# A change to a kernel

A Trainium2 kernel in raw Bass. Each change is traced through the code before it is run; then its result is given, and at the end why.

## The inputs

From the reference program:

~~~python
kernel_name = 'mk_macaron_d1_jaxref_r8_6f883d'
~~~

The reference program's inputs, by name, type and shape:

~~~text
L0_attn_x: float32 [8, 512, 128]
L0_attn_W_dq: float32 [64, 128]
L0_attn_W_uq: float32 [128, 64]
L0_attn_W_dkv: float32 [64, 128]
L0_attn_W_uk: float32 [128, 64]
L0_attn_W_uv: float32 [128, 64]
L0_attn_W_o: float32 [128, 128]
L0_ffn_wqkv: float32 [2, 128, 1536]
L0_ffn_q_scale: float32 [2, 64]
L0_ffn_k_scale: float32 [2, 64]
L0_ffn_wo: float32 [2, 512, 128]
L0_ffn_ln_g: float32 [2, 128]
L0_ffn_ln_b: float32 [2, 128]
L0_ffn_w1: float32 [2, 128, 682]
L0_ffn_b1: float32 [2, 682]
L0_ffn_w2: float32 [2, 341, 128]
L0_ffn_b2: float32 [2, 128]
~~~

## The kernel

This version passes the check below. Parts that the changes do not touch are left out, as marked.

~~~python
from contextlib import ExitStack
import numpy as np
import concourse.bass as bass
from concourse import mybir
F32 = mybir.dt.float32
F32R = mybir.dt.float32r
BF16 = mybir.dt.bfloat16
ALU = mybir.AluOpType
ACT = mybir.ActivationFunctionType
AX_X = mybir.AxisListType.X
P = 128
W = 64
NH, DH = 8, 64
NG, DG = 16, 8
EPS = 1e-5
BIG = -1e30
LG = 4
RS2 = 16
def shape_constants(T):
# ... lines 20 to 28 left out
    rope = np.concatenate([np.tile((tab * k).T, (4, 1)) for tab, k in (
        (c * s, 8 * up), (sn * s, 8 * up), (c / s, up), (sn / s, up))], 1).astype(np.float32)
    row = np.arange(P)[:, None]
    par, key = row // W, row % W
    tok = np.arange(T)[None, :]
    win, i = tok // W, tok % W
    own = (win % 2 == par) & (key <= i)
# ... lines 36 to 48 stand in the diff
    DEPTH, HID = w2.shape[0], w2.shape[1]
    NT = T // P
    NB = B
    NS = NB * NT
# ... lines 53 to 55 left out
    HCS = [HC, HC, HID - 2 * HC]
    CH = NH * DH // P
    GROUPS = NG // LG
    top = ExitStack()
    with top:
        stack = [top]
        phase = [0]
        def sb(name, shape, dt=F32):
            return stack[-1].enter_context(nc.sbuf_tensor(f"{name}_{phase[0]}", shape, dt))
        sems = {}
        def sem(name, kind="setup"):
            if (kind, name) not in sems:
                sems[kind, name] = top.enter_context(nc.semaphore(f"{name}_{kind}"))
            return sems[kind, name]
# ... lines 70 to 82 stand in the diff
        causalb = sb("causalb", [P, P], BF16)
        causaltb = sb("causaltb", [P, P], BF16)
# ... lines 85 to 95 left out
        mhalf = sb("mhalf", [P, NT])
        X = sb("X", [P, NS, P])
# ... lines 98 to 104 stand in the diff
            engines = (nc.sync, nc.tensor, nc.scalar, nc.vector, nc.gpsimd)
            for n, s in enumerate(used):
                engines[n % len(engines)].sem_clear(s)
            nc.all_engine_barrier()
        with ExitStack() as scope:
# ... lines 110 to 113 left out
            keT = sb("keT", [QL, P]); ve = sb("ve", [QL, P])
            b1row = sb("b1row", [2 * DEPTH, HID]); rows = sb("rows", [14, P])
# ... lines 116 to 125 stand in the diff
            columns = sem("columns"); high = sem("high"); kept = sem("kept"); folded = sem("folded")
            LOADS = [0]
            def halves(w, l, c, split):
                part = w[:, l, c * 4 * DH:(c + 1) * 4 * DH]
# ... lines 130 to 132 left out
            with nc.Block() as block:
                @block.sync
                def _(sp):
                    def load(dst, src):
                        sp.dma_start(dst, src).then_inc(loaded, 16)
                        LOADS[0] += 16
                    o = 4 * T
# ... lines 140 to 147 stand in the diff
                    load(wqkv_raw[:, :, :], wqkv.rearrange("l p n -> p l n"))
                    load(w1_s[:, :, :], w1.rearrange("l p n -> p l n"))
                    for l in range(DEPTH):
                        load(wo_s[:, l, :, :], wo[l].rearrange("(c p) n -> p c n", p=P))
# ... lines 152 to 155 left out
                    load(rows[2:4, :], ln_b)
                    load(rows[4:6, :], b2)
                    for n, scale in ((6, q_scale), (10, k_scale)):
                        for l in range(DEPTH):
# ... lines 160 to 167 stand in the diff
                def _(pool):
# ... lines 169 to 176 stand in the diff
                            nc.gpsimd.tensor_tensor(halves(wqkv_l, l, c, True).bitcast(F32R), halves(wqkv_raw, l, c, False),
                                                    halves(wqkv_h, l, c, True), ALU.subtract)
                        nc.gpsimd.tensor_tensor(wqkv_l[:, l, 2 * NH * DH:].bitcast(F32R), wqkv_raw[:, l, 2 * NH * DH:],
                                                wqkv_h[:, l, 2 * NH * DH:], ALU.subtract)
                    pool.wait_ge(high, 2)
                    nc.gpsimd.tensor_tensor(w1_l[:, :, :].bitcast(F32R), w1_s[:, :, :], w1_h[:, :, :], ALU.subtract)
                @block.scalar
                def _(act):
# ... lines 185 to 189 left out
                    last.then_inc(high, 1)
                    act.wait_ge(folded, DEPTH)
                    nc.scalar.activation(w1_h[:, :, :].bitcast(F32R), w1_s[:, :, :], ACT.Copy).then_inc(high, 1)
# ... lines 193 to 223 left out
                def _(dve):
# ... lines 225 to 229 left out
                    nc.vector.tensor_copy(place[:, :], selc[:, LG:LG + 16])
                    nc.vector.tensor_copy(identb[:, :], ident)
                    dve.wait_ge(mm, 3)
                    nc.vector.tensor_copy(cols[:, :], BK[7][:, 0:14]).then_inc(columns, 1)
# ... lines 234 to 248 stand in the diff
                    dve.wait_ge(columns, 2)
                    for l in range(DEPTH):
# ... lines 251 to 254 left out
                        nc.vector.tensor_scalar(w1_s[:, l, :], w1_s[:, l, :], cols[:, l:l + 1], None, ALU.mult).then_inc(folded, 1)
# ... lines 256 to 258 left out
        def norm_stats(dve, S, s):
            nc.vector.bn_stats(stats[:, s % NT, :], X[:, s, :]).then_inc(S["st"], 1)
            dve.wait_ge(S["st"], 2 * s + 1)
            nc.vector.bn_aggr(mv[:, s, :], stats[:, s % NT, :]).then_inc(S["st"], 1)
            if s % NT == NT - 1:
                dve.wait_ge(S["st"], 2 * s + 2)
                nc.vector.tensor_scalar(rstd[:, s - NT + 1:s + 1], mv[:, s - NT + 1:s + 1, 1], EPS, None,
                                        ALU.add).then_inc(S["nvar_ok"], 1)
        def norm_rstd(pool, S, b):
            sl = slice(b * NT, (b + 1) * NT)
            pool.wait_ge(S["nvar_ok"], b + 1)
            nc.gpsimd.tensor_tensor(rstd[:, sl], rstd[:, sl], mhalf[:, 0:NT], ALU.pow).then_inc(S["nrstd_ok"], 1)
        def norm_apply(dve, S, s, dst):
            dve.wait_ge(S["nrstd_ok"], s // NT + 1)
            nc.vector.tensor_scalar(dst, X[:, s, :], mv[:, s, 0:1], rstd[:, s:s + 1],
                                    ALU.subtract, ALU.mult).then_inc(S["u_ok"], 1)
        def ffn_phase(load, store, used):
            with ExitStack() as scope:
                stack.append(scope)
                Z = sb("Z", [P, NB, T + 1])
                U = sb("U", [P, NT, P])
# ... lines 280 to 286 left out
                RN = sb("RN", [P, T])
# ... lines 288 to 305 left out
                S = {n: sem(n, "ffn") for n in (
# ... lines 307 to 310 left out
                x_in = [sem(f"x_in{b}", "ffn") for b in range(NB)]
# ... lines 312 to 315 left out
                with nc.Block() as block:
                    @block.sync
                    def _(sp):
# ... lines 319 to 322 left out
                        for last_use in used:
                            sp.sem_clear(last_use)
                        def norms(u):
                            sp.wait_ge(S["nw_ok"], u + 1)
                            if u >= 1:
                                sp.wait_ge(S["nr_ok"], 4 * u)
                            for m in range(4):
                                for i in range(4):
                                    src = RN[32 * m + 8 * i:32 * m + 8 * i + 1, :]
                                    sp.dma_start(RB[32 * i:32 * i + 32, m, :], src.unsqueeze(1).broadcast_to([1, 32, T])).then_inc(S[f"r_in{m}"], 16)
                        def values(u):
                            sp.wait_ge(S["ve_ok"], 4 * (u + 1))
                            sp.dma_start(V1[0:W, :, :], V0[0:W, :, :]).then_inc(S["v1_ok"], 16)
                            sp.dma_start(V1[W:P, 1:NT, :], V0[W:P, 0:NT - 1, :]).then_inc(S["v1_ok"], 16)
                        def sums(u, g):
                            n = 2 * u + g
                            sp.wait_ge(S["dl_ok"], n + 1)
                            sp.dma_start(sums_d[n % 2], DR[0:P:32, :]).then_inc(S["d_out"], 16)
                            sp.wait_ge(S["d_out"], 16 * (n + 1))
                            if u >= 1:
                                sp.wait_ge(S["wo_in"], u)
                            for e in range(2):
                                src = sums_d[n % 2].rearrange("(j e) n -> e j n", e=2)[e]
                                sp.dma_start(OT[W * e:W * e + W, 2 * g:2 * g + 2, :],
                                             src.unsqueeze(0).broadcast_to([W, 2, T])).then_inc(S[("d0_in", "d1_in")[g]], 16)
                        def variances(u):
                            sp.wait_ge(S["vn_ok"], u + 1)
                            sp.dma_start(vars_d[u % 2], RV[0:P:32, :]).then_inc(S["rv_out"], 16)
                            sp.wait_ge(S["rv_out"], 16 * (u + 1))
                            if u >= 1:
                                sp.wait_ge(S["hn_ok"], u)
                            src = vars_d[u % 2].rearrange("(a k) n -> a (k n)", a=1)
                            sp.dma_start(RB2[:, :], src.broadcast_to([P, T])).then_inc(S["rb_in"], 16)
# ... lines 356 to 374 left out
                    def _(pe):
                        readers = [None] * 8
                        def claim(k, name, count):
                            if readers[k]:
                                pe.wait_ge(*readers[k])
                            readers[k] = (S[name], count)
# ... lines 381 to 388 left out
                        def project(u, m):
                            l = u // NB
                            pe.wait_ge(S["htl_ok"], u + 1)
                            claim(4, "na_ok", 4 * u + m + 1)
                            claim(5, "sb_ok", 4 * u + m + 1)
                            g, e = divmod(m, 2)
                            for z in range(2):
                                o = ((e * 2 + g) * 2 + z) * P
                                for k, (w, h) in enumerate(((wqkv_h, HTH), (wqkv_h, HTL), (wqkv_l, HTH))):
                                    last = nc.tensor.matmul(BK[4 + z][:, :], w[:, l, o:o + P].bitcast(F32R), h[:, :].bitcast(F32R),
                                                            start=(k == 0), stop=(k == 2))
                            last.then_inc(S["pr_in"], 1)
                        def values(u, t, k):
                            l = u // NB
                            pe.wait_ge(S["htl_ok"], u + 1)
                            claim(k, "ve_ok", 4 * u + t + 1)
                            for n, (h, w) in enumerate(((HTH, wqkv_h), (HTH, wqkv_l), (HTL, wqkv_h))):
                                last = nc.tensor.matmul(BK[k][:, :], h[:, t * P:(t + 1) * P].bitcast(F32R),
                                                        w[:, l, 2 * NH * DH:3 * NH * DH].bitcast(F32R),
                                                        start=(n == 0), stop=(n == 2))
                            last.then_inc(S["v_in"], 1)
# ... lines 410 to 549 left out
                    def _(act):
                        chain = [0]
                        def link(ins):
                            chain[0] += 1
                            ins.then_inc(S["ach"], 1)
                            act.wait_ge(S["ach"], chain[0])
                        def high(u):
# ... lines 557 to 575 left out
                        def values(u, t, k):
                            act.wait_ge(S["v_in"], 4 * u + t + 1)
                            if u >= 1:
                                act.wait_ge(S["pv_in"], 4 * u)
                            nc.scalar.activation(V0[:, t, :], BK[k][:, :], ACT.Copy).then_inc(S["ve_ok"], 1)
# ... lines 581 to 621 left out
                        def gate(u, c, k):
# ... lines 623 to 625 left out
                            nc.scalar.activation(GL[0:HCS[c], c, :], BK[k][0:HCS[c], :], ACT.Gelu,
                                                 bias=b1_s[0:HCS[c], u // NB, 1, c:c + 1]).then_inc(S["ge_ok"], 1)
# ... lines 628 to 659 left out
                    def _(dve):
                        chain = [0]
                        def link(ins):
                            chain[0] += 1
                            ins.then_inc(S["dch"], 1)
                            dve.wait_ge(S["dch"], chain[0])
# ... lines 666 to 755 left out
                        def outward(u, k):
                            l, b = divmod(u, NB)
                            bias = cols[:, 4 + l:5 + l]
# ... lines 759 to 815 left out
                    def _(pool):
                        nc.gpsimd.memset(Z[W:P, :, 0:1], 0.0).then_inc(S["preset"], 1)
                        pool.wait_ge(S["preset"], 1)
                        nc.gpsimd.memset(V1[W:P, 0, :], 0.0).then_inc(S["preset"], 1)
                        pool.wait_ge(S["preset"], 2)
# ... lines 821 to 823 left out
                        def low(u):
                            pool.wait_ge(S["hth_ok"], u + 1)
                            nc.gpsimd.tensor_tensor(HTL[:, :].bitcast(F32R), Z[:, u % NB, 0:T], HTH[:, :],
                                                    ALU.subtract).then_inc(S["htl_ok"], 1)
                        def rotate(u, m):
                            pool.wait_ge(S["na_ok"], 4 * u + m + 1)
                            pool.wait_ge(S["nb_ok"], 4 * u + m + 1)
                            if u >= 1:
                                pool.wait_ge(S["s_in"], 2 * (u - 1) + m // 2 + 1)
                            nc.gpsimd.tensor_tensor(QK[:, m, 0, :], TP[:, 2, :], TP[:, 1, :], ALU.subtract)
                            nc.gpsimd.tensor_tensor(QK[:, m, 1, :], TP[:, 0, :], TP[:, 3, :], ALU.add).then_inc(S["ad_ok"], 1)
                        def norms(u, m):
                            pool.wait_ge(S["ad_ok"], 4 * u + m + 1)
                            pool.wait_ge(S[f"r_in{m}"], 64 * (u + 1))
                            nc.gpsimd.tensor_tensor(QK[:, m, :, :], QK[:, m, :, :],
                                                    RB[:, m, :].unsqueeze(1).to_broadcast([P, 2, T]),
                                                    ALU.mult).then_inc(S["nr_ok"], 1)
                        def hidden(u):
                            pool.wait_ge(S["s2_ok"], u + 1)
                            pool.wait_ge(S["rb_in"], 16 * (u + 1))
                            nc.gpsimd.tensor_tensor(DC[:, :], DC[:, :], RB2[:, :], ALU.mult).then_inc(S["hn_ok"], 1)
                        def low_hidden(u):
                            pool.wait_ge(S["hnh_ok"], u + 1)
                            nc.gpsimd.tensor_tensor(HNL[:, :].bitcast(F32R), DC[:, :], HNH[:, :],
                                                    ALU.subtract).then_inc(S["hnl_ok"], 1)
# ... lines 849 to 867 left out
        def mla_phase(used):
            with ExitStack() as scope:
                stack.append(scope)
                ALLG = NB * GROUPS
                FILLS = [((3, 0),), ((2, 0), (0, 3 * P)), ((1, 0),)]
                DIAG = [(3 * P, T), (2 * P, T), (P, 2 * P)]
                FILLS_T = [((0, 0),), ((3, 0), (1, P)), ((2, 0),)]
                DIAG_T = [(0, P), (0, 2 * P), (0, P)]
                WIDTH_T = [T, T, 2 * P]
                AT_T = {j: n * T + o for n, fill in enumerate(FILLS_T) for j, o in fill}
                READY = {j: 2 * n + 2 for n, fill in enumerate(FILLS_T) for j, o in fill}
                UN = 2 * len(FILLS)
# ... lines 880 to 888 stand in the diff
                STEPS = ALLU + Y_LAG + 1
                def batch_at(m, at):
                    G, r = divmod(m, UN)
                    b = G // GROUPS + 1
                    return b if b < NB and (G % GROUPS, r) == at else None
                def group_at(m, lag):
                    G, r = divmod(m - lag, UN)
                    return G if r == 0 and 0 <= G < ALLG else None
                def at(m):
                    return m + max(0, m - T_LAG)
# ... lines 899 to 914 stand in the diff
                VL = sb("VL", [P, 2, NT, NG, 32])
                PTL = sb("PTL", [P, 2, LG, 2 * T + 2 * P])
                OTL = sb("OTL", [P, T])
                RL = sb("RL", [P, NT, LG])
# ... lines 919 to 932 stand in the diff
                        def claim(k, name, count):
                            if readers[k]:
                                pe.wait_ge(*readers[k])
                            readers[k] = (S[name], count)
                        def xt(b):
                            pe.wait_ge(S["u_ok"], NT * (b + 1))
                            claim(B_PREP, "xt_ok", b + 1)
                            for t in range(NT):
                                last = pe.transpose(BK[B_PREP][:, t * P:(t + 1) * P], U[:, b % 2, t, :], ident)
                            last.then_inc(S["xt_in"], 1)
                        def values(b):
                            pe.wait_ge(S["xt_ok"], b + 1)
# ... lines 945 to 975 stand in the diff
                            lo, hi = DIAG[f]
                            for e in range(2):
                                nc.tensor.matmul(pair[:, e, lo:hi], identb[:, :],
                                                 causalb[:, :].unsqueeze(1).to_broadcast([P, (hi - lo) // P, P]),
                                                 start=True, stop=False, skip_group_check=True)
                            for i, o in FILLS[f]:
                                N = (i + 1) * P
                                for e in range(2):
                                    rows = slice(32 * (h0 + e), 32 * (h0 + e) + 32)
# ... lines 985 to 988 left out
                            last.then_inc(S["s_in"], 1)
                        def turn_max(G):
                            pe.wait_ge(S["nm_ok"], UN * (G + 1))
# ... lines 992 to 995 left out
                        def scores_t(m):
                            G, r = divmod(m, UN)
                            f, h0 = r // 2, r % 2 * 2
                            if r == 0:
                                pe.wait_ge(S["qc_ok"], G + 1)
# ... lines 1001 to 1007 stand in the diff
                                    rows = slice(32 * (h0 + e), 32 * (h0 + e) + 32)
                                    nc.tensor.matmul(pair[:, e, o:o + N],
# ... lines 1010 to 1015 stand in the diff
                                                        start=False, stop=True, skip_group_check=True)
                            last.then_inc(S["t_in"], 1)
                        def attend(G, j):
                            pe.wait_ge(S["ex_ok"], UN * G + READY[j])
                            if j == 0:
                                pe.wait_ge(S["vl_ok"], G // GROUPS + 1)
                                if G == 0:
                                    pe.wait_ge(S["preset"], 1)
# ... lines 1024 to 1031 left out
                        def turn_out(G):
                            claim(B_O, "y_ok", G + 1)
                            for t in range(NT):
                                last = pe.transpose(BK[B_O][:, t * P:(t + 1) * P], OTL[:, t * P:(t + 1) * P], ident)
# ... lines 1036 to 1044 stand in the diff
                            if r == C_AT and 1 <= G <= ALLG:
# ... lines 1046 to 1057 stand in the diff
                                scores_t(m - T_LAG)
                            for j in PV_LAG:
                                g = group_at(m, PV_LAG[j])
# ... lines 1061 to 1066 left out
                    def _(act):
                        def values(b):
                            act.wait_ge(S["v_in"], b + 1)
                            if b >= 2:
                                act.wait_ge(S["o_in"], GROUPS * (b - 1))
# ... lines 1072 to 1088 stand in the diff
                            act.wait_ge(S["t_in"], m + 1)
                            if r == 0 and G >= 2:
# ... lines 1091 to 1093 left out
                        def turn_out(G):
                            act.wait_ge(S["o_in"], G + 1)
                            if G >= 1:
                                act.wait_ge(S["y_in"], G)
                            nc.scalar.activation(OTL[:, :], BK[B_O][:, :], ACT.Copy).then_inc(S["ot_ok"], 1)
# ... lines 1099 to 1113 stand in the diff
                            if batch_at(m, VL_AT):
                                values(batch_at(m, VL_AT))
# ... lines 1116 to 1125 stand in the diff
                                high_x(batch_at(m, XT_AT))
                    @block.vector
                    def _(dve):
                        chain = [0]
                        def link(ins):
                            chain[0] += 1
                            ins.then_inc(S["dch"], 1)
                            dve.wait_ge(S["dch"], chain[0])
                        def xt(b):
                            dve.wait_ge(S["xt_in"], b + 1)
                            if b >= 2:
                                dve.wait_ge(S["v_in"], b - 1)
                            nc.vector.tensor_copy(XT[:, b % 2, :], BK[B_PREP][:, :]).then_inc(S["xt_ok"], 1)
# ... lines 1139 to 1147 stand in the diff
                            dve.wait_ge(S["s_in"], m + 1)
                            if r == 0 and G < 2:
                                dve.wait_ge(S["nm_zero"], 1)
# ... lines 1151 to 1154 left out
                                                               PAIR[at(m) % RING][:, :, o:o + (i + 1) * P],
                                                               AX_X, ALU.max, negate=True)
# ... lines 1157 to 1163 stand in the diff
                                                    ALU.add).then_inc(S["qc_ok"], 1)
                        def result(G):
# ... lines 1166 to 1170 left out
                            nc.vector.tensor_tensor(Y[:, :, :, :], O[:, :, :, 0:DG],
                                                    RL[:, :, :].unsqueeze(3).to_broadcast([P, NT, LG, DG]),
                                                    ALU.mult).then_inc(S["y_ok"], 1)
                        for t in range(NT):
# ... lines 1175 to 1196 stand in the diff
                                maxima(m)
                            if batch_at(m, XT_AT):
# ... lines 1199 to 1223 stand in the diff
                            xs = X[:, b * NT:(b + 1) * NT, g * LG * DG:(g + 1) * LG * DG]
                            nc.gpsimd.tensor_tensor(xs, xs, Y[:, :, :, :].rearrange("p t h d -> p t (h d)"),
# ... lines 1226 to 1251 stand in the diff
_INS = ["L0_attn_x", "L0_attn_W_dq", "L0_attn_W_uq", "L0_attn_W_dkv", "L0_attn_W_uk", "L0_attn_W_uv", "L0_attn_W_o",
        "L0_ffn_wqkv", "L0_ffn_q_scale", "L0_ffn_k_scale", "L0_ffn_wo", "L0_ffn_ln_g", "L0_ffn_ln_b", "L0_ffn_w1",
# ... lines 1254 to 1273 left out
~~~

## The check

Each version is built for the chip and then run in the instruction-level simulator with its race detector on. The run must end, and the outputs must be finite and agree with the reference within bounds. A version can fail by a data race, a semaphore race, a deadlock, NaN or inf, wrong values, a read of memory that it has not written, or a refusal by the build. The simulator fills memory that was never written with NaN and refuses most reads of bytes that still belong to an earlier tile.

## Change 1, to the kernel above

~~~diff
--- before.py
+++ after.py
@@ -36,13 +36,12 @@
     prev = (win % 2 != par) & (win > 0) & (key >= i)
     band = np.where(own | prev, 0.0, BIG).astype(np.float32)
     causal = np.where(np.arange(P)[None, :] <= np.arange(P)[:, None], 0.0, BIG).astype(np.float32)
-    part = row % 32 // DG
-    split = [part == 2, part == 1, row % 32 == 24]
+    one = [row % 32 == 24]
     hsum = row // 32 == np.arange(32)[None, :] // 8
     cent = np.eye(P) - 1.0 / P
     pick = row // 16 == np.arange(4)[None, :]
     place = row % 16 == np.arange(16)[None, :]
-    return np.concatenate([rope, band, causal, causal.T, np.eye(P)] + split + [hsum, cent, pick, place], 1).astype(np.float32)
+    return np.concatenate([rope, band, causal, causal.T, np.eye(P)] + one + [hsum, cent, pick, place], 1).astype(np.float32)
 def macaron(nc, x, W_dq, W_uq, W_dkv, W_uk, W_uv, W_o, wqkv, q_scale, k_scale, wo, ln_g, ln_b,
             w1, b1, w2, b2, consts, out):
     B, T, C = x.shape
@@ -70,13 +69,11 @@
         PAIR = [top.enter_context(nc.psum_tensor(f"banks{2 * i}", [P, 2, 512], F32)) for i in range(4)]
         BK = [PAIR[i // 2][:, i % 2, :] for i in range(8)]
         tab = sb("tab", [P, 2, 2, T])
-        cst = sb("cst", [P, P + 3 + 32 + P])
+        cst = sb("cst", [P, P + 1 + 32 + P])
         ident = cst[:, 0:P]
-        low_q = cst[:, P:P + 1]
-        low_k = cst[:, P + 1:P + 2]
-        one_row = cst[:, P + 2:P + 3]
-        hsum = cst[:, P + 3:P + 35]
-        cent = cst[:, P + 35:2 * P + 35]
+        one_row = cst[:, P:P + 1]
+        hsum = cst[:, P + 1:P + 33]
+        cent = cst[:, P + 33:2 * P + 33]
         pick = sb("pick", [4 * 16, LG])
         place = sb("place", [4 * 16, 16])
         bandb = sb("bandb", [P, T], BF16)
@@ -98,7 +95,7 @@
         stats = sb("stats", [P, NT, 6])
         mv = sb("mv", [P, NS, 2])
         rstd = sb("rstd", [P, NS])
-        folded_d = nc.dram_tensor("folded_d", (P, 2 * GROUPS * P + P), F32).ap()
+        folded_d = nc.dram_tensor("folded_d", (P, 3 * P), F32).ap()
         sums_d = nc.dram_tensor("sums_d", (2, LG, T), F32).ap()
         vars_d = nc.dram_tensor("vars_d", (2, NT, P), F32).ap()
         def clear_all(used):
@@ -116,10 +113,7 @@
             w1_s = sb("w1_s", [P, DEPTH, 2 * HID])
             masks = sb("masks", [P, T + 2 * P])
             selc = sb("selc", [4 * 16, LG + 16])
-            fold = sb("fold", [P, 2 * GROUPS * P + P])
-            Wq_s = fold[:, 0:GROUPS * P].rearrange("p (h r d) -> p h r d", h=NG, r=4)
-            Wk_s = fold[:, GROUPS * P:2 * GROUPS * P].rearrange("p (h r d) -> p h r d", h=NG, r=4)
-            Wv_s = fold[:, 2 * GROUPS * P:]
+            fold = sb("fold", [P, 3, P])
             b1raw = sb("b1raw", [HC, 3, 2 * DEPTH])
             wqkv_raw = sb("wqkv_raw", [P, DEPTH, 3 * NH * DH])
             loaded = sem("loaded"); preset = sem("preset"); mm = sem("mm"); copied = sem("copied")
@@ -140,8 +134,8 @@
                     load(tab[:, :, :, :].rearrange("p a b t -> p (a b t)"), consts[:, 0:o])
                     load(masks[:, :], consts[:, o:o + T + 2 * P])
                     o += T + 2 * P
-                    load(cst[:, :], consts[:, o:o + 2 * P + 35])
-                    o += 2 * P + 35
+                    load(cst[:, :], consts[:, o:o + 2 * P + 33])
+                    o += 2 * P + 33
                     load(selc[:, :], consts[0:4 * 16, o:o + LG + 16])
                     load(dq[:, :], W_dq); load(uq[:, :], W_uq); load(dkv[:, :], W_dkv)
                     load(uk[:, :], W_uk); load(uv[:, :], W_uv); load(wom[:, :], W_o)
@@ -160,8 +154,7 @@
                             load(rows[n + 2 * l:n + 2 * l + 2, :].rearrange("z (h d) -> z h d", h=4),
                                  scale[l].rearrange("(z d) -> z d", z=2).unsqueeze(1).broadcast_to([2, 4, DH // 2]))
                     sp.wait_ge(copied, 8)
-                    sp.wait_ge(preset, 5)
-                    sp.dma_start(folded_d, fold[:, :]).then_inc(kept, 16)
+                    sp.dma_start(folded_d, fold[:, :, :].rearrange("p s e -> p (s e)")).then_inc(kept, 16)
                     sp.wait_ge(kept, 16)
                 NL = LOADS[0]
                 @block.gpsimd
@@ -169,8 +162,6 @@
                     nc.gpsimd.memset(mean32[:, :], 1.0 / C).then_inc(preset, 1)
                     nc.gpsimd.memset(ones32[:, :], 1.0).then_inc(preset, 1)
                     nc.gpsimd.memset(mhalf[:, :], -0.5).then_inc(preset, 1)
-                    nc.gpsimd.memset(Wq_s[:, :, 3, :], 0.0).then_inc(preset, 1)
-                    nc.gpsimd.memset(Wk_s[:, :, 3, :], 0.0).then_inc(preset, 1)
                     pool.wait_ge(high, 1)
                     for l in range(DEPTH):
                         for c in range(4):
@@ -234,15 +225,12 @@
                     for c in range(3):
                         last = nc.vector.tensor_copy(b1raw[0:HCS[c], c, :], BK[7][0:HCS[c], 16 * (c + 1):16 * (c + 1) + 2 * DEPTH])
                     last.then_inc(columns, 1)
-                    def stacked(bank):
-                        return bank[:, 0:P].rearrange("p (h d) -> p h d", h=NG).unsqueeze(2) \
-                            .to_broadcast([P, NG, 3, DG])
                     for n, (dst, src, factor) in enumerate([
                             (uqT[:, :], BK[0][0:QL, 0:P], 1.0), (woT[:, :], BK[1][:, 0:P], 1.0),
                             (WqT[:, :], BK[3][:, 0:P], 1.0),
-                            (Wq_s[:, :, 0:3, :], stacked(BK[4]), float(DG) ** -0.5),
+                            (fold[:, 0, :], BK[4][:, 0:P], float(DG) ** -0.5),
                             (ve[:, :], BK[5][0:QL, 0:P], 1.0), (keT[:, :], BK[6][0:QL, 0:P], 1.0),
-                            (Wv_s[:, :], BK[0][:, 0:P], 1.0), (Wk_s[:, :, 0:3, :], stacked(BK[1]), 1.0)]):
+                            (fold[:, 2, :], BK[0][:, 0:P], 1.0), (fold[:, 1, :], BK[1][:, 0:P], 1.0)]):
                         dve.wait_ge(mm, [1, 2, 4, 5, 6, 7, 8, 9][n])
                         nc.vector.tensor_scalar(dst, src, factor, None, ALU.mult).then_inc(copied, 1)
                     dve.wait_ge(mm, 10)
@@ -880,9 +868,10 @@
                 ALLU = ALLG * UN
                 RING = 3
                 B_O, B_PREP = 6, 7
-                AHEAD, QRING, KRING = 2, 3, 4
-                C_AT, Q_AT, K_AT = 1, 2, 4
-                XT_AT, XL_AT, V_AT, VL_AT = (AHEAD, 0), (AHEAD, 1), (AHEAD, 5), (AHEAD + 1, 0)
+                QRING, KRING = 3, 4
+                C_AT = 1
+                XT_AT, XL_AT, Q_AT, K_AT, V_AT = (1, 2), (1, 3), (1, 4), (1, 5), (2, 0)
+                QL_AT, KL_AT, VL_AT = (1, 5), (2, 0), (2, 2)
                 T_LAG = UN + 2
                 PV_LAG = {0: T_LAG + 4, 1: T_LAG + 5, 3: T_LAG + 5, 2: T_LAG + 7}
                 YT_LAG, Y_LAG = T_LAG + 8, T_LAG + 9
@@ -899,16 +888,14 @@
                 def at_t(m):
                     return min(m + T_LAG + 1, ALLU) + m
                 U = sb("U", [P, 2, NT, P])
-                fold = sb("fold", [P, 2 * GROUPS * P + P])
-                fold_h = sb("fold_h", [P, 2, GROUPS, P])
-                fold_l = sb("fold_l", [P, 2, GROUPS, P])
-                Wqk_s = fold[:, 0:2 * GROUPS * P].rearrange("p (s g e) -> p s g e", s=2, g=GROUPS)
-                Wv_s = fold[:, 2 * GROUPS * P:]
+                fold = sb("fold", [P, 3, P])
+                fold_h = sb("fold_h", [P, 2, P])
+                fold_l = sb("fold_l", [P, 2, P])
                 XT = sb("XT", [P, 2, T])
                 XTH = sb("XTH", [P, 2, T])
                 XTL = sb("XTL", [P, 2, T])
-                RAW = sb("RAW", [P, 2, T])
-                HI = sb("HI", [P, 2, T])
+                HIGH = sb("HIGH", [P, 2, 2, T])
+                LOW = sb("LOW", [P, 2, 2, T])
                 QS = sb("QS", [P, QRING, T])
                 QC = sb("QC", [P, 2, T])
                 KS = sb("KS", [P, KRING, T])
@@ -919,14 +906,33 @@
                 Y = sb("Y", [P, NT, LG, DG])
                 NM = sb("NM", [P, 2, NT, P])
                 S = {n: sem(n, "mla") for n in (
-                    "preset nm_zero fold_in fh_ok fl_ok xt_in xt_ok xh_ok xl_ok q_in k_in v_in rq_ok rk_ok hi_ok qs_ok ks_ok vl_ok s_in nm_ok "
+                    "preset nm_zero fold_in fh_ok fl_ok xt_in xt_ok xh_ok xl_ok q_in k_in v_in qh_ok kh_ok ql_ok kl_ok rows_ok vl_ok s_in nm_ok "
                     "c_in qc_ok t_in ex_ok o_in ot_ok y_in y_ok x_ok dch st nvar_ok nrstd_ok u_ok").split()}
+                qs_in = [sem(f"qs_in{i}", "mla") for i in range(QRING)]
+                ks_in = [sem(f"ks_in{i}", "mla") for i in range(KRING)]
                 with nc.Block() as block:
                     @block.sync
                     def _(sp):
-                        sp.dma_start(fold[:, :], folded_d).then_inc(S["fold_in"], 16)
+                        sp.dma_start(fold[:, :, :].rearrange("p s e -> p (s e)"), folded_d).then_inc(S["fold_in"], 16)
                         for last_use in used:
                             sp.sem_clear(last_use)
+                        def rows(dst, G, n, arrived, terms):
+                            b, g = divmod(G, GROUPS)
+                            for r, src in enumerate(terms):
+                                for h in range(LG):
+                                    head = (g * LG + h) * DG
+                                    sp.dma_start(dst[32 * h + r * DG:32 * h + (r + 1) * DG, G % n, :],
+                                                 src[head:head + DG, b % 2, :]).then_inc(arrived[G % n], 16)
+                        sp.wait_ge(S["rows_ok"], 1)
+                        for G in range(ALLG):
+                            sp.wait_ge(S["ql_ok"], G // GROUPS + 1)
+                            if G >= QRING:
+                                sp.wait_ge(S["qc_ok"], G - QRING + 1)
+                            rows(QS, G, QRING, qs_in, (HIGH[:, 0, :, :], HIGH[:, 0, :, :], LOW[:, 0, :, :]))
+                            sp.wait_ge(S["kl_ok"], G // GROUPS + 1)
+                            if G >= KRING:
+                                sp.wait_ge(S["t_in"], UN * (G - KRING + 1))
+                            rows(KS, G, KRING, ks_in, (HIGH[:, 1, :, :], LOW[:, 1, :, :], HIGH[:, 1, :, :]))
                     @block.tensor
                     def _(pe):
                         readers = [None] * 8
@@ -945,31 +951,29 @@
                             claim(B_PREP, "vl_ok", b + 1)
                             for t in range(NT):
                                 last = nc.tensor.matmul(BK[B_PREP][:, t * P:(t + 1) * P], XT[:, b % 2, t * P:(t + 1) * P],
-                                                        Wv_s, start=True, stop=True)
+                                                        fold[:, 2, :], start=True, stop=True)
                             last.then_inc(S["v_in"], 1)
-                        def project(G, s):
-                            b, g = divmod(G, GROUPS)
+                        def project(b, s, ready):
+                            pe.wait_ge(S["xl_ok"], b + 1)
+                            if b == 0:
+                                pe.wait_ge(S["fl_ok"], 1)
+                            claim(B_PREP, ready, b + 1)
                             terms = ((fold_h, XTH), (fold_h, XTL), (fold_l, XTH))
                             for n, (w, h) in enumerate(terms):
-                                last = nc.tensor.matmul(BK[B_PREP][:, :], w[:, s, g, :].bitcast(F32R),
+                                last = nc.tensor.matmul(BK[B_PREP][:, :], w[:, s, :].bitcast(F32R),
                                                         h[:, b % 2, :].bitcast(F32R), start=(n == 0), stop=(n == 2))
                             return last
-                        def queries(G):
-                            pe.wait_ge(S["xl_ok"], G // GROUPS + 1)
-                            if G == 0:
-                                pe.wait_ge(S["fl_ok"], 1)
-                            claim(B_PREP, "rq_ok", G + 1)
-                            project(G, 0).then_inc(S["q_in"], 1)
-                        def keys(G):
-                            claim(B_PREP, "rk_ok", G + 1)
-                            project(G, 1).then_inc(S["k_in"], 1)
+                        def queries(b):
+                            project(b, 0, "ql_ok").then_inc(S["q_in"], 1)
+                        def keys(b):
+                            project(b, 1, "kl_ok").then_inc(S["k_in"], 1)
                         place = [0]
                         def scores(m):
                             G, r = divmod(m, UN)
                             f, h0 = r // 2, r % 2 * 2
                             if r == 0:
-                                pe.wait_ge(S["qs_ok"], G + 1)
-                                pe.wait_ge(S["ks_ok"], G + 1)
+                                pe.wait_ge(qs_in[G % QRING], 16 * 3 * LG * (G // QRING + 1))
+                                pe.wait_ge(ks_in[G % KRING], 16 * 3 * LG * (G // KRING + 1))
                             pair = PAIR[place[0] % RING]
                             claim(place[0] % RING, "nm_ok", m + 1)
                             place[0] += 1
@@ -1001,7 +1005,6 @@
                             pair = PAIR[place[0] % RING]
                             claim(place[0] % RING, "ex_ok", m + 1)
                             place[0] += 1
-                            lo, hi = DIAG_T[f]
                             for j, o in FILLS_T[f]:
                                 N = T - j * P
                                 for e in range(2):
@@ -1010,6 +1013,7 @@
                                                      KS[rows, G % KRING, j * P:(j + 1) * P].bitcast(F32R),
                                                      QC[rows, G % 2, j * P:T].bitcast(F32R),
                                                      start=(o == 0), stop=False, skip_group_check=True)
+                            lo, hi = DIAG_T[f]
                             for e in range(2):
                                 last = nc.tensor.matmul(pair[:, e, lo:hi], identb[:, :],
                                                         causaltb[:, :].unsqueeze(1).to_broadcast([P, (hi - lo) // P, P]),
@@ -1036,9 +1040,8 @@
                             last.then_inc(S["y_in"], 1)
                         xt(0)
                         pe.wait_ge(S["fold_in"], 16)
-                        for G in range(AHEAD):
-                            queries(G)
-                            keys(G)
+                        queries(0)
+                        keys(0)
                         values(0)
                         for m in range(STEPS):
                             G, r = divmod(m, UN)
@@ -1046,12 +1049,12 @@
                                 turn_max(G - 1)
                             if batch_at(m, XT_AT):
                                 xt(batch_at(m, XT_AT))
+                            if batch_at(m, Q_AT):
+                                queries(batch_at(m, Q_AT))
+                            if batch_at(m, K_AT):
+                                keys(batch_at(m, K_AT))
                             if batch_at(m, V_AT):
                                 values(batch_at(m, V_AT))
-                            if r == Q_AT and G + AHEAD < ALLG:
-                                queries(G + AHEAD)
-                            if r == K_AT and G + AHEAD < ALLG:
-                                keys(G + AHEAD)
                             if m < ALLU:
                                 scores(m)
                             if 0 <= m - T_LAG < ALLU:
@@ -1072,17 +1075,17 @@
                             nc.scalar.activation(VL[:, b % 2, :, :, 0:DG],
                                                  BK[B_PREP][:, :].rearrange("p (t h d) -> p t h d", t=NT, h=NG),
                                                  ACT.Copy).then_inc(S["vl_ok"], 1)
-                        def raw_q(G):
-                            act.wait_ge(S["q_in"], G + 1)
-                            if G >= 1:
-                                act.wait_ge(S["qs_ok"], G)
-                            nc.scalar.activation(RAW[:, 0, :], BK[B_PREP][:, :], ACT.Copy).then_inc(S["rq_ok"], 1)
-                        def raw_k(G):
-                            act.wait_ge(S["k_in"], G + 1)
-                            if G >= 1:
-                                act.wait_ge(S["ks_ok"], G)
-                            nc.scalar.activation(RAW[:, 1, :], BK[B_PREP][:, :], ACT.Identity,
-                                                 bias=one_row).then_inc(S["rk_ok"], 1)
+                        def high_q(b):
+                            act.wait_ge(S["q_in"], b + 1)
+                            if b >= 2:
+                                act.wait_ge(qs_in[(GROUPS * (b - 1) - 1) % QRING],
+                                            16 * 3 * LG * ((GROUPS * (b - 1) - 1) // QRING + 1))
+                            nc.scalar.activation(HIGH[:, 0, b % 2, :].bitcast(F32R), BK[B_PREP][:, :],
+                                                 ACT.Copy).then_inc(S["qh_ok"], 1)
+                        def high_k(b):
+                            act.wait_ge(S["k_in"], b + 1)
+                            nc.scalar.activation(HIGH[:, 1, b % 2, :].bitcast(F32R), BK[B_PREP][:, :],
+                                                 ACT.Copy).then_inc(S["kh_ok"], 1)
                         def softmax_exp(m):
                             G, r = divmod(m, UN)
                             f, h0 = r // 2, r % 2 * 2
@@ -1099,15 +1102,14 @@
                         def high_x(b):
                             act.wait_ge(S["xt_ok"], b + 1)
                             if b >= 2:
-                                act.wait_ge(S["k_in"], (b - 1) * GROUPS)
+                                act.wait_ge(S["k_in"], b - 1)
                             nc.scalar.activation(XTH[:, b % 2, :].bitcast(F32R), XT[:, b % 2, :],
                                                  ACT.Copy).then_inc(S["xh_ok"], 1)
                         act.wait_ge(S["fold_in"], 16)
-                        nc.scalar.activation(fold_h[:, :, :, :].bitcast(F32R), Wqk_s, ACT.Copy).then_inc(S["fh_ok"], 1)
+                        nc.scalar.activation(fold_h[:, :, :].bitcast(F32R), fold[:, 0:2, :], ACT.Copy).then_inc(S["fh_ok"], 1)
                         high_x(0)
-                        for G in range(AHEAD):
-                            raw_q(G)
-                            raw_k(G)
+                        high_q(0)
+                        high_k(0)
                         values(0)
                         for m in range(STEPS):
                             G, r = divmod(m, UN)
@@ -1116,10 +1118,10 @@
                             g = group_at(m, YT_LAG)
                             if g is not None:
                                 turn_out(g)
-                            if r == Q_AT + 1 and G + AHEAD < ALLG:
-                                raw_q(G + AHEAD)
-                            if r == K_AT + 1 and G + AHEAD < ALLG:
-                                raw_k(G + AHEAD)
+                            if batch_at(m, QL_AT):
+                                high_q(batch_at(m, QL_AT))
+                            if batch_at(m, KL_AT):
+                                high_k(batch_at(m, KL_AT))
                             if 0 <= m - T_LAG < ALLU:
                                 softmax_exp(m - T_LAG)
                             if batch_at(m, XT_AT):
@@ -1139,9 +1141,13 @@
                         def low_x(b):
                             dve.wait_ge(S["xh_ok"], b + 1)
                             if b >= 2:
-                                dve.wait_ge(S["k_in"], (b - 1) * GROUPS)
+                                dve.wait_ge(S["k_in"], b - 1)
                             nc.vector.tensor_tensor(XTL[:, b % 2, :].bitcast(F32R), XT[:, b % 2, :], XTH[:, b % 2, :],
                                                     ALU.subtract).then_inc(S["xl_ok"], 1)
+                        def low_rows(b, s, high, low):
+                            dve.wait_ge(S[high], b + 1)
+                            nc.vector.tensor_tensor(LOW[:, s, b % 2, :].bitcast(F32R), BK[B_PREP][:, :],
+                                                    HIGH[:, s, b % 2, :], ALU.subtract).then_inc(S[low], 1)
                         def maxima(m):
                             G, r = divmod(m, UN)
                             f, h0 = r // 2, r % 2 * 2
@@ -1157,7 +1163,7 @@
                             last.then_inc(S["nm_ok"], 1)
                         def add_max(G):
                             dve.wait_ge(S["c_in"], G + 1)
-                            dve.wait_ge(S["qs_ok"], G + 1)
+                            dve.wait_ge(qs_in[G % QRING], 16 * 3 * LG * (G // QRING + 1))
                             if G >= 2:
                                 dve.wait_ge(S["t_in"], UN * (G - 1))
                             nc.vector.tensor_tensor(QC[:, G % 2, :].bitcast(F32R), BK[B_PREP][:, :], QS[:, G % QRING, :],
@@ -1175,22 +1181,32 @@
                             norm_stats(dve, S, t)
                         for t in range(NT):
                             norm_apply(dve, S, t, U[:, 0, t, :])
+                        nc.vector.tensor_copy(KS[:, :, :].bitcast(F32R), one_row.unsqueeze(2).to_broadcast([P, KRING, T]))
+                        nc.vector.memset(QS[:, :, :], 0.0).then_inc(S["rows_ok"], 1)
                         xt(0)
                         low_x(0)
+                        low_rows(0, 0, "qh_ok", "ql_ok")
+                        low_rows(0, 1, "kh_ok", "kl_ok")
                         for m in range(STEPS):
                             G, r = divmod(m, UN)
                             b = G // GROUPS + 1
-                            if b < NB and G % GROUPS == 0 and r >= UN - NT:
-                                norm_stats(dve, S, b * NT + r - (UN - NT))
+                            if b < NB and G % GROUPS == 0 and r < NT:
+                                norm_stats(dve, S, b * NT + r)
+                            if b < NB and (G % GROUPS, r) in ((0, 5), (1, 0), (1, 1)):
+                                t = ((0, 5), (1, 0), (1, 1)).index((G % GROUPS, r))
+                                if t == 0 and b >= 2:
+                                    dve.wait_ge(S["xt_in"], b - 1)
+                                for tt in ((0, 1), (2,), (3,))[t]:
+                                    norm_apply(dve, S, b * NT + tt, U[:, b % 2, tt, :])
                             g = group_at(m, Y_LAG)
                             if g is not None:
                                 result(g)
-                            if b < NB and G % GROUPS == 1 and r >= UN - NT:
-                                if r == UN - NT and b >= 2:
-                                    dve.wait_ge(S["xt_in"], b - 1)
-                                norm_apply(dve, S, b * NT + r - (UN - NT), U[:, b % 2, r - (UN - NT), :])
                             if batch_at(m, XL_AT):
                                 low_x(batch_at(m, XL_AT))
+                            if batch_at(m, QL_AT):
+                                low_rows(batch_at(m, QL_AT), 0, "qh_ok", "ql_ok")
+                            if batch_at(m, KL_AT):
+                                low_rows(batch_at(m, KL_AT), 1, "kh_ok", "kl_ok")
                             if r == C_AT and 1 <= G <= ALLG:
                                 add_max(G - 1)
                             if m < ALLU:
@@ -1199,25 +1215,6 @@
                                 xt(batch_at(m, XT_AT))
                     @block.gpsimd
                     def _(pool):
-                        chain = [0]
-                        def link(ins):
-                            chain[0] += 1
-                            ins.then_inc(S["hi_ok"], 1)
-                            pool.wait_ge(S["hi_ok"], chain[0])
-                        def stack_q(G):
-                            pool.wait_ge(S["rq_ok"], G + 1)
-                            link(nc.gpsimd.tensor_scalar(HI[:, 0, :].bitcast(F32R), RAW[:, 0, :], low_q, None, ALU.mult))
-                            if G >= QRING:
-                                pool.wait_ge(S["qc_ok"], G - QRING + 1)
-                            nc.gpsimd.tensor_tensor(QS[:, G % QRING, :].bitcast(F32R), RAW[:, 0, :], HI[:, 0, :],
-                                                    ALU.subtract).then_inc(S["qs_ok"], 1)
-                        def stack_k(G):
-                            pool.wait_ge(S["rk_ok"], G + 1)
-                            link(nc.gpsimd.tensor_scalar(HI[:, 1, :].bitcast(F32R), RAW[:, 1, :], low_k, None, ALU.mult))
-                            if G >= KRING:
-                                pool.wait_ge(S["t_in"], UN * (G - KRING + 1))
-                            nc.gpsimd.tensor_tensor(KS[:, G % KRING, :].bitcast(F32R), RAW[:, 1, :], HI[:, 1, :],
-                                                    ALU.subtract).then_inc(S["ks_ok"], 1)
                         def add_result(G):
                             b, g = divmod(G, GROUPS)
                             pool.wait_ge(S["y_ok"], G + 1)
@@ -1226,26 +1223,21 @@
                                                     ALU.add).then_inc(S["x_ok"], 1)
                         norm_rstd(pool, S, 0)
                         pool.wait_ge(S["fh_ok"], 1)
-                        nc.gpsimd.tensor_tensor(fold_l[:, :, :, :].bitcast(F32R), Wqk_s, fold_h[:, :, :, :],
+                        nc.gpsimd.tensor_tensor(fold_l[:, :, :].bitcast(F32R), fold[:, 0:2, :], fold_h[:, :, :],
                                                 ALU.subtract).then_inc(S["fl_ok"], 1)
                         nc.gpsimd.memset(NM[:, :, :, :], 0.0).then_inc(S["nm_zero"], 1)
-                        for G in range(AHEAD):
-                            stack_q(G)
-                            stack_k(G)
-                            if G == 0:
-                                nc.gpsimd.memset(VL[:, :, :, :, DG:DG + 1], 1.0)
-                                nc.gpsimd.memset(VL[:, :, :, :, DG + 1:32], 0.0).then_inc(S["preset"], 1)
-                        for n in range(ALLG + 2):
-                            if n % GROUPS == 1 and n // GROUPS + 1 < NB:
-                                norm_rstd(pool, S, n // GROUPS + 1)
-                            if n + AHEAD < ALLG:
-                                stack_q(n + AHEAD)
-                                stack_k(n + AHEAD)
-                            if 0 <= n - 2 < ALLG:
-                                add_result(n - 2)
+                        nc.gpsimd.memset(VL[:, :, :, :, DG:DG + 1], 1.0)
+                        nc.gpsimd.memset(VL[:, :, :, :, DG + 1:32], 0.0).then_inc(S["preset"], 1)
+                        for m in range(STEPS):
+                            G, r = divmod(m, UN)
+                            if r == 4 and G % GROUPS == 0 and G // GROUPS + 1 < NB:
+                                norm_rstd(pool, S, G // GROUPS + 1)
+                            g = group_at(m, Y_LAG)
+                            if g is not None:
+                                add_result(g)
                 stack.pop()
                 phase[0] += 1
-                return list(S.values())
+                return list(S.values()) + qs_in + ks_in
         used = ffn_phase(load=True, store=False, used=[])
         used = mla_phase(used)
         clear_all(ffn_phase(load=False, store=True, used=used))
~~~

### Trace

1. Hunks in order.
   - Consts: three split columns become `one`.
   - `cst`: width P+1+32+P. `folded_d`: (P, 3*P).
   - Setup `fold`: [P,3,P]. The `preset` 5 wait and two memsets go, and the copies target `fold[:, s, :]`.
   - Schedule constants: `C_AT = 1`, `Q_AT=(1,4)`, `K_AT=(1,5)`, `V_AT=(2,0)`, `QL_AT=(1,5)`, `KL_AT=(2,0)`, `VL_AT=(2,2)`, `XT_AT=(1,2)`, `XL_AT=(1,3)`.
   - Buffers: `RAW`, `HI` go; `HIGH`, `LOW` come, with `qs_in`, `ks_in`, `rows_ok`.
   - Sync: twelve row DMAs per group for each of QS and KS.
   - PE: `project` per batch into bank 7; `DIAG_T` line moved.
   - ACT: `high_q`, `high_k`. DVE: `low_rows`, presets, norm steps moved. Pool: stacking goes, loop per step.

2. Constants. ident 128 + one 1 + hsum 32 + cent 128 = 289 = 2P+33. Slices: `one_row` 128:129, `hsum` 129:161, `cent` 161:289. The load and the offset both use 2P+33. `fold` holds 384 columns, equal to `folded_d`, and slots 0, 1 and 2 are written by the copies counted in `copied` 8 before the DMA out. Nothing reads a fourth part any more, so the removed memsets leave no gap.

3. Are rows 24 to 31 of QS and KS defined? DMAs fill 32h+8r for r = 0..2, hence rows 0 to 23 of each block. `tensor_copy(KS...)` writes `one_row` everywhere (1 at row 24, 0 elsewhere) and `memset(QS)` writes 0. The increment `rows_ok` sits on the second of two DVE operations, and the Trainium skill's PSUM page calls the VectorE queue strict FIFO. The terms Q (H,H,L) with K (H,L,H) give QhKh + QhKl + QlKh, the intended split.

4. Reuse of row slots. QS slot: rows(G) waits `qc_ok` ≥ G-2, i.e. `add_max(G-3)`, which follows `c_in` and therefore `scores(G-3)`. KS slot: `t_in` ≥ 6(G-3), so all of `scores_t(G-4)`. Counts: 12 DMAs × 16 = 192 per visit. For G=3 slot 0 the wait is 384; the G=6 increments need `qc_ok` ≥ 4, which follows a DVE wait on that same 384. No increment from a later visit can satisfy an earlier one.

5. Does `high_q(2)` overwrite HIGH while G=1 or G=2 DMAs still read it? Its own wait names only G=3's slot. It also waits `q_in` ≥ 3, which PE gives at G=5, r=4, after `scores` has waited on `qs_in` and `ks_in` for G up to 5. That orders every batch 0 row DMA, for the Q half and through `k_in` for the K half.

6. Operands. `low_rows` takes one PSUM input (bank 7) and one SBUF input. It waits `qh_ok`/`kh_ok`, so ACT and DVE do not read bank 7 together. PE's next claim waits `ql_ok` or `kl_ok`, the later reader.

7. Norm steps for b=1. Stats at m=0..3, `norm_rstd` at m=4, applies at m=5 (t 0,1), m=6 (t 2), m=7 (t 3), PE `xt` at m=8. Complete in time.

8. Bank 7 schedule on PE for b=1, with UN=6 and T_LAG=8:
   - m=7: `turn_max(0)`; reader `qc_ok`.
   - m=8: `xt(1)`; reader `xt_ok` 2.
   - m=10: `queries(1)`, needs `xl_ok` 2 from DVE at m=9; reader `ql_ok` 2.
   - m=11: `keys(1)` waits `ql_ok` 2. ACT gives `high_q(1)` at m=11 before its exp, and DVE `low_rows` at m=11 before its maxima. Met.
   - m=12: `values(1)` waits `kl_ok` 2, given by ACT and DVE at m=12 likewise. Met. Reader now `("vl_ok", 2)`.
   - m=13: G=2, r=1, so `turn_max(1)` runs first in the step.

9. Who gives `vl_ok` 2 at m=13? `add_max` reads `BK[B_PREP]`, so `turn_max` writes bank 7. Its claim line falls in the omitted 992 to 995, but the bank is the one `values(1)` has just filled and any claim of it waits `vl_ok` ≥ 2. ACT's `values(0)` gave 1. ACT's `values(1)` runs under `batch_at(m, VL_AT)` with `VL_AT = (2, 2)`: m=14.

10. Can ACT reach step 14? In step 13 ACT executes `softmax_exp(13 - 8)`, i.e. `softmax_exp(5)`, whose line is `act.wait_ge(S["t_in"], m + 1)`: `t_in` ≥ 6. The sixth `t_in` comes from `scores_t(5)`, which PE issues at its step 13 under `scores_t(m - T_LAG)`, after `turn_max(1)` in program order. PE sits at `vl_ok` ≥ 2; ACT sits at `t_in` ≥ 6. Each increment lies behind the other's wait. DVE cannot help, since neither semaphore is its own.

11. Did the former schedule have this shape? `V_AT` was (2,5) and `VL_AT` (3,0): ACT drained at m=18 before its exp, and the next `turn_max` came at m=19. The new pair (2,0), (2,2) straddles r=1, where `C_AT` falls. The first group pass (m=7) has no values pending, so the stall begins with batch 1. The `b >= 2` branches indicate several batches.

12. Remaining: `result(g)` on DVE at r=5 precedes `low_rows`, while PE `keys` waits on the latter. PE's `turn_out` lag is in an omitted line, and this matters only from m=35, after the stall.

13. Forecast: the row slots, the HIGH reuse and the constants close. The PE/ACT cycle at m=13 holds on every schedule, because both orders are program order. If the omitted lines held no claim, bank 7 would instead be overwritten under ACT's read, but the `claim` pattern on every other visible bank 7 writer points to the wait. The run is expected to stop in a deadlock.

Verdict before the run: it deadlocks (chance of passing: 6 in 100).

### Result

The version deadlocked.

~~~text
DeadlockException: Deadlock detected!
simulate(): machine quiescent with 61 timeline(s) still parked — deadlock:
  core 0 I-10843: parked on SemWait { wait: SyncWait { sync_type: semaphore, id: 202, ant_name: Some("qc_ok_mla"), wait_mode: sem_ge_imm, wait_value: Some(2), wait_reg: None }, receive_overhead_ns: 0 }
  core 0 I-11794: parked on SemWait { wait: SyncWait { sync_type: semaphore, id: 198, ant_name: Some("vl_ok_mla"), wait_mode: sem_ge_imm, wait_value: Some(2), wait_reg: None }, receive_overhead_ns: 29 }
~~~

## Trying a fix

Steps 9 and 10 found this. The parked `vl_ok_mla` wait for 2 is `turn_max(1)`; the `qc_ok_mla` wait for 2 fits Sync's rows for G=4, downstream. `VL_AT` must drain bank 7 before `softmax_exp(5)`, yet after `high_k(1)`: only (2, 1) does both.

~~~diff
--- before.py
+++ after.py
@@ -872,5 +872,5 @@
                 C_AT = 1
                 XT_AT, XL_AT, Q_AT, K_AT, V_AT = (1, 2), (1, 3), (1, 4), (1, 5), (2, 0)
-                QL_AT, KL_AT, VL_AT = (1, 5), (2, 0), (2, 2)
+                QL_AT, KL_AT, VL_AT = (1, 5), (2, 0), (2, 1)
                 T_LAG = UN + 2
                 PV_LAG = {0: T_LAG + 4, 1: T_LAG + 5, 3: T_LAG + 5, 2: T_LAG + 7}
~~~

PE issues `values(1)` at step 12, and ACT now drains it at the head of step 13, needing only `v_in` 2. `vl_ok` 2 then releases `turn_max(1)`. For batch 2 the drain falls at step 37, after group 3's last attend at step 33. The remaining risk is step 35: `result(3)` precedes `low_rows`, so PE's `turn_out(3)` must already have run. Its lag is left out, likely `YT_LAG`, which gives step 34. Chance of passing: 85 in 100.

The patched version passed the check.

The run confirms that draining at m=13 breaks the PE/ACT cycle and that no second stall follows; the patched version was not run on a chip. The patch cures the fault and keeps the whole change, giving up one step of slack between fill and drain. `V_AT = (2, 1)` with `VL_AT` left alone would also order the fill after `turn_max(1)`. The `YT_LAG` reading guessed at a left-out line; the pass does not identify it.

## Why change 1 failed

The deciding rule comes from the code: program order on two queues plus two semaphore waits. Before the change the copy stood at m=18, ahead of that step's exp, and the next `turn_max` at m=19, so the copy needed nothing that PE issues after that claim. A chip would hang too, since the Trainium skill's hang-debugging page lists unsatisfiable semaphore waits as a cause. Not run there.

The trace in hindsight. The forecast was right. Steps 8 to 10 decided it, and a recount gives the same numbers.

Step 9 rested on the left-out lines of `turn_max` for its claim. The message settles that with the park on `vl_ok_mla`, which also closes step 13's alternative of an overwrite. Step 12 left the order of `turn_out` and `result` at m=35 open. The patched version keeps those lines and lags, and its run ended without a deadlock.

To carry over. When a change moves the step at which a shared PSUM bank is filled or drained, list that bank's next claim on PE and check that the draining engine reaches its copy before any wait on work PE issues after that claim.
